# Edge-sort phase with fewer, wider Vector instructions (two-bank PSUM reads, pair-interleaved fields, batched records) and a four-deep output ring

A Trainium2 kernel in raw Bass, reviewed for correctness before it was run.

## The reference

~~~python
import numpy as np
import jax
import jax.numpy as jnp
def _softmax(x, axis=-1):
    return jax.nn.softmax(x, axis=axis)
def _gelu(x):
    return jax.nn.gelu(x, approximate=True)
def _silu(x):
    return jax.nn.silu(x)
def _sigmoid(x):
    return jax.nn.sigmoid(x)
def _layernorm(x, axis=-1, eps=1e-05):
    m = jnp.mean(x, axis=axis, keepdims=True)
    v = jnp.var(x, axis=axis, keepdims=True)
    return (x - m) / jnp.sqrt(v + eps)
def _scatter_add(tgt, idx, src, axis=0):
    return tgt.at[idx].add(src)
def _segment_sum(src, seg, n):
    return jax.ops.segment_sum(src, seg, n)
kernel_name = 'mk_gnn_ffn_d1_gnn_r8_060b37'
def setup_inputs(seed: int=0):
    np.random.seed(seed)
    _w = jnp.asarray
    def _rec_inputs():
        import jax
        import jax.numpy as jnp
        _gk = jax.random.key(seed)
        x = -0.0002117 + 1 * jax.random.normal(jax.random.fold_in(_gk, 1), (12500, 256), jnp.float32)
        _s = jax.random.randint(jax.random.fold_in(_gk, 2), (100000,), 0, 12500, jnp.int32)
        _d = jax.random.randint(jax.random.fold_in(_gk, 3), (100000,), 0, 12500, jnp.int32)
        _loop = jnp.arange(12500, dtype=jnp.int32)
        src = jnp.concatenate([_s, _d, _loop])
        dst = jnp.concatenate([_d, _s, _loop])
        _o = jnp.argsort(dst, stable=True)
        src = src[_o]
        dst = dst[_o]
        edge_weight = jax.random.uniform(jax.random.fold_in(_gk, 12), (212500,), jnp.float32, 0.0, 1)
        return (x, src, dst, edge_weight)
    x, src, dst, edge_weight = _rec_inputs()
    def _L0_gnn_setup():
        import jax, jax.numpy as jnp
        import numpy as np
        N_NODES = 12500
        N_EDGES = 400000
        IN_C = 256
        OUT_C = 256
        key = jax.random.key(seed)
        k1, k2, k3, k4, k5 = jax.random.split(key, 5)
        limit = float(np.sqrt(6.0 / (IN_C + OUT_C)))
        W = jax.random.uniform(k2, (IN_C, OUT_C), jnp.float32, -limit, limit)
        return {'x': jax.random.normal(k1, (N_NODES, IN_C), jnp.float32), 'W': W, 'bias': jnp.zeros((OUT_C,), jnp.float32), 'edge_row': jax.random.randint(k3, (N_EDGES,), 0, N_NODES, jnp.int32), 'edge_col': jax.random.randint(k4, (N_EDGES,), 0, N_NODES, jnp.int32), 'edge_val': jax.random.uniform(k5, (N_EDGES,), jnp.float32)}
    _L0_gnn_all = _L0_gnn_setup()
    _L0_gnn_in = {k: v for k, v in _L0_gnn_all.items() if k in ('W', 'bias')}
    del _L0_gnn_all
    def _L0_ffn_setup():
        import jax, jax.numpy as jnp
        import numpy as np
        E = 8
        K = 2
        D = 256
        H = 512
        DOUT = 256
        EPS = 1e-05
        key = jax.random.key(seed)
        ks = jax.random.split(key, 9)
        s = 0.02
        return {'x': jax.random.normal(ks[0], (4, 1024, D), jnp.float32), 'gamma': 1.0 + 0.05 * jax.random.normal(ks[1], (D,), jnp.float32), 'beta': 0.05 * jax.random.normal(ks[2], (D,), jnp.float32), 'Wr': 0.01 * jax.random.normal(ks[3], (D, E), jnp.float32), 'br': jnp.zeros((E,), jnp.float32), 'W1': s * jax.random.normal(ks[4], (E, D, H), jnp.float32), 'b1': s * jax.random.normal(ks[5], (E, H), jnp.float32), 'W2': s * jax.random.normal(ks[6], (E, H, DOUT), jnp.float32), 'b2': s * jax.random.normal(ks[7], (E, DOUT), jnp.float32)}
    _L0_ffn_all = _L0_ffn_setup()
    _L0_ffn_in = {k: v for k, v in _L0_ffn_all.items() if k in ('gamma', 'beta', 'Wr', 'br', 'W1', 'b1', 'W2', 'b2')}
    del _L0_ffn_all
    return {'x': x, 'src': src, 'dst': dst, 'edge_weight': edge_weight, 'L0_gnn_W': _L0_gnn_in['W'], 'L0_gnn_bias': _L0_gnn_in['bias'], 'L0_ffn_gamma': _L0_ffn_in['gamma'], 'L0_ffn_beta': _L0_ffn_in['beta'], 'L0_ffn_Wr': _L0_ffn_in['Wr'], 'L0_ffn_br': _L0_ffn_in['br'], 'L0_ffn_W1': _L0_ffn_in['W1'], 'L0_ffn_b1': _L0_ffn_in['b1'], 'L0_ffn_W2': _L0_ffn_in['W2'], 'L0_ffn_b2': _L0_ffn_in['b2']}
def reference(x, src, dst, edge_weight, L0_gnn_W, L0_gnn_bias, L0_ffn_gamma, L0_ffn_beta, L0_ffn_Wr, L0_ffn_br, L0_ffn_W1, L0_ffn_b1, L0_ffn_W2, L0_ffn_b2):
    import jax
    import jax.numpy as jnp
    def _L0_gnn_ref(x, W, bias, edge_row, edge_col, edge_val):
        import jax, jax.numpy as jnp
        import numpy as np
        N_NODES = 12500
        N_EDGES = 400000
        IN_C = 256
        OUT_C = 256
        h = x @ W
        msgs = h[edge_col] * edge_val[:, None]
        agg = jax.ops.segment_sum(msgs, edge_row, num_segments=N_NODES)
        return agg + bias
    def _L0_ffn_ref(x, gamma, beta, Wr, br, W1, b1, W2, b2):
        import jax, jax.numpy as jnp
        import numpy as np
        E = 8
        K = 2
        D = 256
        H = 512
        DOUT = 256
        EPS = 1e-05
        mu = jnp.mean(x, axis=-1, keepdims=True)
        var = jnp.mean(jnp.square(x - mu), axis=-1, keepdims=True)
        xn = (x - mu) * jax.lax.rsqrt(var + EPS) * gamma + beta
        logits = jnp.einsum('bsd,de->bse', xn, Wr) + br
        top_vals, top_idx = jax.lax.top_k(logits, K)
        w = jax.nn.softmax(top_vals, axis=-1)
        w_full = jnp.einsum('bsk,bske->bse', w, jax.nn.one_hot(top_idx, E, dtype=w.dtype))
        y = jnp.zeros(x.shape[:-1] + (DOUT,), x.dtype)
        for e in range(E):
            h = jax.nn.gelu(jnp.einsum('bsd,dh->bsh', xn, W1[e]) + b1[e], approximate=False)
            y_e = jnp.einsum('bsh,hd->bsd', h, W2[e]) + b2[e]
            y = y + y_e * w_full[..., e, None]
        return y
    x = x + _L0_gnn_ref(_layernorm(x, axis=-1), L0_gnn_W, L0_gnn_bias, src, dst, edge_weight)
    x = x + _L0_ffn_ref(_layernorm(x, axis=-1)[None], L0_ffn_gamma, L0_ffn_beta, L0_ffn_Wr, L0_ffn_br, L0_ffn_W1, L0_ffn_b1, L0_ffn_W2, L0_ffn_b2)[0]
    return x
_drawn_inputs = setup_inputs
def setup_inputs(seed=0):
    import zlib
    import numpy as np
    out = dict(_drawn_inputs(seed))
    spreads = {'L0_gnn_bias': (0.0, 0.1), 'L0_ffn_br': (0.0, 0.373)}
    factors = {'L0_ffn_gamma': 8.0,
     'L0_ffn_beta': 8.0,
     'L0_ffn_Wr': 3.777,
     'L0_ffn_W1': 2.729,
     'L0_ffn_b1': 31.643,
     'L0_ffn_b2': 8.0}
    for name, (base, spread) in spreads.items():
        noise = np.random.default_rng([zlib.crc32(name.encode()), seed]).standard_normal(out[name].shape)
        drawn = base * np.exp(spread * noise) if base else spread * noise
        out[name] = jnp.asarray(drawn.astype(out[name].dtype))
    for name, factor in factors.items():
        out[name] = (out[name] * factor).astype(out[name].dtype)
    return out
~~~

## The kernel before

This version passed the check below.

Parts that the change does not touch are left out, as marked.

~~~python
import concourse.bass as bass
from concourse import mybir
from contextlib import ExitStack
def gnn_moe_layer_kernel(
    nc: bass.Bass,
    x: bass.AP,
    src: bass.AP,
    dst: bass.AP,
    edge_weight: bass.AP,
    gnn_W: bass.AP,
    gnn_bias: bass.AP,
    gamma: bass.AP,
    beta: bass.AP,
    Wr: bass.AP,
    br: bass.AP,
    W1: bass.AP,
    b1: bass.AP,
    W2: bass.AP,
    b2: bass.AP,
    h_table: bass.AP,
    edge_list: bass.AP,
    out: bass.AP,
):
# ... lines 24 to 28 left out
    ALU = mybir.AluOpType
    ACT = mybir.ActivationFunctionType
    ds = bass.ds
    AX = mybir.AxisListType
    P = 128
    N, D = x.shape
    E = src.shape[0]
    NE, _, HID = W1.shape
    KD = D // P
    KH = HID // P
    NT = -(-N // P)
    PAD = NT * P - N
    EPS = 1e-5
    WSCALE = 64.0
    GC = 26
    NGRP = -(-E // (P * GC))
    CH = NGRP * GC
    COLS = E // P
    LEFT = E - COLS * P
    NBK = 4
    BC = CH // NBK
    BG = NGRP // NBK
    RUN = 8
    POS = 4096
    ROWS = POS // RUN
    Q = POS // P
    RQ = Q // RUN
    NF = 4
    BATCH = 4
    NB = NGRP // BATCH
    B1 = NT + 1
    HALF = NT // 2
    assert CH == NBK * BC and BC == BG * GC and BC <= 512 and GC % 2 == 0 and PAD > 0
    assert GC * P + NT * (RUN - 1) < POS and NT % 2 == 0 and NGRP % BATCH == 0 and LEFT > 0
    WORDS = 24
    LROWS = NGRP * ROWS
    NU = LROWS // P
    RU = 4
    RL = 8
    TR = 8
    KPER = WORDS // 4
    assert (LROWS + RU * P) * KPER <= edge_list.shape[0] and NU % RL == 0
    SB = 4
    NSET = NT // (2 * SB)
    NEX = NSET * NE
    NHC = NE * KH
    routed = [t for t in range(NT) if t % (2 * SB) >= SB or t >= 2 * SB * NSET]
    place_of = {t: j for j, t in enumerate(routed)}
    NR = len(routed)
    R0 = 2 * NR // 3
    parts = [R0, NR - R0]
    BLK = 2 * P
    RZ = 4
    RX = 4
    NBP = max(parts) + NE
    NBLK = [n + NE for n in parts]
    CPE = -(-max(parts) * P // BLK) + 1
    EROWS = CPE * BLK
    PROWS = NE * EROWS + BLK
    LAST = [routed[R0 - 1], routed[NR - 1]]
    ctx = ExitStack()
    with ctx:
        ctx.enter_context(nc.allow_non_contiguous_dma(reason="small constants, one element per row"))
        def sb(name, shape, dt):
            return ctx.enter_context(nc.sbuf_tensor(name, shape, dt))
        def sem(name):
            return ctx.enter_context(nc.semaphore(name))
        SIZE = {fp32: 4, fp16: 2, i32: 4, u32: 4, u16: 2}
# ... lines 97 to 176 left out
        wT = sb("wT", [P, P], fp32)
        rel = sb("rel", [P, RUN], fp16)
        UNIT = RUN * 2 * D
        TGT = 2 * RUN * P
        AREA = 2 * (RU * UNIT + TR * TGT + RUN * P + 4 * KD * SB * P + 4 * KH * SB * P) + 4 * (2 * SB * D + 4 * SB * P) + 4 * 6 * D
        area = sb("area", [P, AREA // 4], fp32)
        class Carve:
            def __init__(self, at=0):
                self.at = at
            def __call__(self, dt, *dims):
                n = SIZE[dt]
                for d in dims:
                    n *= d
# ... lines 190 to 192 left out
                if dt is not fp32:
                    a = a.bitcast(dt)
                if len(dims) == 1:
                    return a
                names = "abcde"[:len(dims)]
                return a.rearrange(f"p ({' '.join(names)}) -> p {' '.join(names)}",
                                   **{c: d for c, d in zip(names[1:], dims[1:])})
        node = Carve()
        stage = node(fp16, RU * UNIT)
        target = node(fp16, TR * TGT)
        equal = node(fp16, RUN // 2, P, 2)
        back = node.at
        acc = node(fp32, 2, SB, D)
# ... lines 206 to 211 left out
        zt = node(fp32, 4, D)
        blk = Carve()
        zin = blk(fp32, RZ, 2, D)
        zT32 = blk(fp32, KD, BLK)
        zTh = blk(fp16, 2, KD, BLK)
        zTl = blk(fp16, 2, KD, BLK)
        hc32 = blk(fp32, KH, BLK)
        hch = blk(fp16, 2, KH, BLK)
        hcl = blk(fp16, 2, KH, BLK)
        yo = blk(fp32, 2, 2, D)
        yg = blk(fp32, RX, 2, D)
        xr = blk(fp32, RX, D)
        ot = blk(fp32, 2, D)
        zero_b = blk(fp32, 2 * D)
        b2_f = blk(fp32, NE * D)
        b2_h = blk(fp16, NE * D)
        b2_z = blk(fp16, NE * D)
        assert blk.at <= back
        sort = Carve()
        src_i = sort(i32, CH)
        dst_i = sort(i32, CH)
        wgt = sort(fp32, CH)
        bucket_h = sort(fp16, CH)
        half_h = sort(fp16, CH)
        field = sort(fp16, NF, CH)
        at_masks = sort.at
        ohs = sort(fp16, 2, GC // 2, P, 2)
        rhs = sort(fp16, 2, GC // 2, NF, Q, 2)
        after = sort.at
        masks = Carve(at_masks)
        mask1 = masks(fp16, 4, CH)
        assert masks.at <= after
        masks = Carve(at_masks)
        mask2 = masks(fp16, 2, 2, CH)
        maskp = masks(u16, 2, CH)
        assert masks.at <= after
        scratch = Carve(at_masks)
        sh_b = scratch(i32, CH)
        sh_f = scratch(fp32, CH)
        bkt_b = scratch(i32, CH)
        tmp_b = scratch(i32, CH)
        assert scratch.at <= after
        carry = sort(fp16, CH)
        at_late = sort.at
        s_h = sort(fp16, CH)
        q_h = sort(fp16, CH)
        eqq = sort(fp16, 2, GC // 2, Q, 2)
# ... lines 259 to 296 left out
        first8 = sort(fp32, NGRP)
        coef = sort(fp16, NGRP, NF)
        base_c = sort(fp32, 1)
        base_b = sort(fp32, P)
# ... lines 301 to 304 left out
        fin_f = sort(fp32, NU)
        incl = src_i.bitcast(fp32)
        exc = dst_i.bitcast(fp32)
        posp = wgt
        pos_i = src_i
        pos_j = dst_i
        spent = Carve()
        low3 = spent(i32, BATCH, Q)
        bint = spent(i32, BATCH, Q)
        rown = spent(i32, BATCH, Q)
        where_f = spent(fp32, BATCH, RQ)
        cmp_h = spent(fp16, 2, ROWS)
        assert spent.at <= 4 * CH
        bank = [ctx.enter_context(nc.psum_tensor(f"bank{i}", [P, 512], fp32)) for i in range(8)]
        psA, psH, psY, psT, psM = bank[0], bank[2:6], [bank[1], bank[6]], bank[7][:, 0:2 * P], bank[7][:, 2 * P:4 * P]
        ps_lnT, ps_row = bank[6], bank[7]
        psR, psC = bank[7][:, 288:288 + NE], bank[7][:, 320:320 + NE]
        psZ = bank[0]
        zs = nc.dram_tensor("zs", (2 * PROWS, D), fp32).ap()
        ys = [nc.dram_tensor(f"ys{h}", (NBLK[h] * BLK, D), fp32).ap() for h in range(2)]
        z_rows = nc.dram_tensor("z_rows", (NR * P, D), fp32).ap()
        ps_cnt, ps_pos, ps_out, ps_dst, ps_tab = bank[0:4], bank[0:4], bank[4:6], bank[0:2], bank[4]
        ps_tab2 = bank[5]
        s_pad = sem("s_pad")
        s_edges = sem("s_edges")
# ... lines 330 to 435 left out
        s_yo = sem("s_yo")
        s_yst = sem("s_yst")
        s_yg = [sem(f"s_yg{i}") for i in range(RX)]
        s_xr = [sem(f"s_xr{i}") for i in range(RX)]
        s_part = sem("s_part")
        s_o = sem("s_o")
        s_ofin = [sem("s_ofin0"), sem("s_ofin1")]
        def reached(eng, s, value, gate=True):
            if isinstance(value, int):
                if value > 0:
                    eng.wait_ge(s, value)
                return
            eng.wait_ge(s, value)
            if gate:
                eng.sem_inc(s_gate, 1)
        NSMALL = 3 * KD + NHC + SB + 2
        OWN = 11
        OWN3 = OWN + 1
        OFFSET = float(POS // 2 + POS * (POS // 2))
        def rows_of(t):
            return min(P, N - t * P)
        step1 = {54 + 2 * k: k for k in range((NT - 54) // 2)}
        step2 = {i: len(step1) + i for i in range(NT // 2)}
        step3 = {g: len(step1) + len(step2) + g for g in range(NT + 1 - len(step1) - len(step2))}
        assert max(step3) < NGRP and max(step3.values()) == NT
        def out_rows(t):
            return out[t * P - PAD:(t + 1) * P - PAD, :]
        def part_of(j):
            return 0 if j < R0 else 1
# ... lines 465 to 468 left out
        NBL = sum(NBLK)
# ... lines 470 to 489 left out
        def _(sp):
# ... lines 491 to 541 left out
            for k in range(4):
                sp.wait_ge(s_scat[k], 16 * BATCH * RQ * (NB // 4))
            units = list_v.rearrange("(u p) w -> p u w", p=P)
            sp.dma_start(listed[:, 0:RU, :], units[:, 0:RU, :]).then_inc(s_list, 16)
# ... lines 546 to 559 left out
            def load_z(j):
                if j >= 4:
                    sp.wait_ge(s_put[j % 4], 32 * (j // 4))
                p = routed[j] % 2
                sp.wait_ge(s_zst[p], 16 * len([t for t in routed[:j + 1] if t % 2 == p]))
                sp.dma_start(zt[:, j % 4, :], z_rows[j * P:(j + 1) * P, :]).then_inc(s_zt[j % 4], 16)
            def load_block(n):
# ... lines 567 to 569 left out
                if m < RZ:
                    sp.wait_ge(s_fills[h], 16 * (NE + 1))
                    upto_j = R0 if h == 0 else NR
                    for k in range(4):
                        sp.wait_ge(s_put[k], 32 * len(range(k, upto_j, 4)))
                row = sp.value_load(row_i[0:1, h, m:m + 1], min_val=0, max_val=2 * PROWS - BLK)
                sp.dma_start(zin[:, n % RZ, :, :], zs[ds(row, BLK), :].rearrange("(a p) d -> p a d", p=P)).then_inc(
# ... lines 577 to 587 left out
            for n in range(RZ, NBL):
                for j in range(loaded, min(NR, loaded + 3)):
                    load_z(j)
                    if j == NR - 1:
                        fill_of(sp, 1)
                loaded = min(NR, loaded + 3)
                load_block(n)
        @block.gpsimd
        def _(pool):
            nc.gpsimd.memset(ident[:, :], 0.0).then_inc(s_const, 1)
            nc.gpsimd.memset(before_f[:, :], 1.0).then_inc(s_const, 1)
            nc.gpsimd.iota(iota_i[:, :], pattern=[[1, ROWS]], base=0, channel_multiplier=0).then_inc(s_const, 1)
            nc.gpsimd.iota(part_i[:, :, :], pattern=[[0, BATCH], [1, RQ]], base=0,
                           channel_multiplier=RQ).then_inc(s_const, 1)
            pool.wait_ge(s_const, 4)
            nc.gpsimd.affine_select(out=ident[:, :], in_=ident[:, :], compare_op=ALU.not_equal, fill=1.0,
                                    base=0, pattern=[[-1, P]], channel_multiplier=1).then_inc(s_const, 1)
            nc.gpsimd.affine_select(out=before_f[:, :], in_=before_f[:, :], compare_op=ALU.is_gt, fill=0.0,
                                    base=0, pattern=[[1, P]], channel_multiplier=-1).then_inc(s_const, 1)
            pool.wait_ge(s_cast, 2)
            nc.gpsimd.tensor_tensor(field[:, 3, :], wgt[:, :], field[:, 2, :], ALU.subtract).then_inc(s_wfield, 1)
            def low_rows(t):
                pool.wait_ge(s_hrow, t + 1)
                nc.gpsimd.tensor_tensor(hrow_hl[:, t % 2, D:2 * D], hrow[:, t % 2, :], hrow_hl[:, t % 2, 0:D],
                                        ALU.subtract).then_inc(s_hhl, 1)
            def low_weights(n):
                e, second = n // 2, n % 2
                hi = (w2h if second else w1h)[:, e, :, :].rearrange("p k n -> p (k n)")
                lo = (w2l if second else w1l)[:, e, :, :].rearrange("p k n -> p (k n)")
                pool.wait_ge(s_whi, n + 1)
                nc.gpsimd.tensor_tensor(lo, wstage[:, n % 2, :], hi, ALU.subtract).then_inc(s_wlo, 1)
            def scatter(B):
                pool.wait_ge(s_posted, B + 1)
                pool.wait_ge(s_wrec, B + 1)
                for j in range(BATCH):
                    for r in range(RQ):
                        pool.indirect_dma_start(
                            out=list_v,
# ... lines 626 to 663 left out
            for j in range(NR):
                pool.wait_ge(s_slot, j + 1)
                pool.wait_ge(s_zt[j % 4], 16 * ring_count(j, 4))
                for k in range(2):
                    pool.indirect_dma_start(
                        out=zs, out_offset=bass.IndirectOffsetOnAxis(ap=slot_i[:, j, k:k + 1], axis=0),
                        in_=zt[:, j % 4, :], in_offset=None).then_inc(s_put[j % 4], 16)
            for j in range(NR):
                if j == 0:
                    pool.wait_ge(s_backs, 2)
                    pool.wait_ge(s_yst, 16 * NBLK[0])
                if j == R0:
                    pool.wait_ge(s_yst, 16 * NBL)
                p = routed[j] % 2
                if j >= RX:
                    pool.wait_ge(s_o, j - RX + 1)
                pool.wait_ge(s_xst[p], 16 * len([t for t in routed[:j + 1] if t % 2 == p]))
                pool.dma_start(xr[:, j % RX, :], out_rows(routed[j])).then_inc(s_xr[j % RX], 16)
                for k in range(2):
                    pool.indirect_dma_start(
                        out=yg[:, j % RX, k, :], out_offset=None, in_=ys[part_of(j)],
                        in_offset=bass.IndirectOffsetOnAxis(ap=back_i[:, j, k:k + 1], axis=0)).then_inc(s_yg[j % RX], 16)
        @block.scalar
        def _(act):
            act.wait_ge(s_prep, 4)
            nc.scalar.activation(half_h[:, :], bkt_b[:, :], ACT.Copy).then_inc(s_cast, 1)
            nc.scalar.activation(field[:, 2, :], wgt[:, :], ACT.Copy).then_inc(s_cast, 1)
            act.wait_ge(s_prep, 7)
            nc.scalar.activation(field[:, 1, :], src_i[:, :], ACT.Copy).then_inc(s_cast, 1)
            act.wait_ge(s_prep, 8)
            nc.scalar.activation(field[:, 0, :], dst_i[:, :], ACT.Copy).then_inc(s_cast, 1)
            def norm(t):
                act.wait_ge(s_scale, 1 + t // HALF)
                act.wait_ge(s_xb[t % 3], 16 * (t // 3 + 1))
                if t >= 2:
                    act.wait_ge(s_lntr, t - 1)
                nc.scalar.activation(zb[t % 2][:, :], xb[:, t % 3, :], ACT.Identity, scale=rsa[:, t:t + 1],
                                     bias=nba[:, t:t + 1]).then_inc(s_zb, 1)
            def rows(k):
                if k >= 1:
                    t = k - 1
                    act.wait_ge(s_hmm, t + 1)
                    if t >= 2:
                        act.wait_ge(s_hhl, t - 1)
                        act.wait_ge(s_hst[t % 2], 16 * (t // 2))
                    nc.scalar.activation(hrow_hl[:, t % 2, 0:D], ps_row[:, 0:D], ACT.Copy)
                    nc.scalar.activation(hrow[:, t % 2, :], ps_row[:, 0:D], ACT.Copy).then_inc(s_hrow, 1)
                if k < NT:
                    act.wait_ge(s_lntr, k + 1)
                    if k >= 2:
                        act.wait_ge(s_hmm, k - 1)
                    nc.scalar.activation(lnt[:, k % 2, :], ps_lnT[:, 0:KD * P], ACT.Copy).then_inc(s_lnt, 1)
                if k + 1 < NT:
                    norm(k + 1)
# ... lines 718 to 732 left out
            def weights_of(B):
                act.wait_ge(s_posted, B + 1)
                if B >= 4:
                    act.wait_ge(s_scat[B % 4], 16 * BATCH * RQ * (B // 4))
                fields = ps_out[B % 2][:, :].rearrange("p (j f r k) -> p j f r k", j=BATCH, f=NF, r=RQ)
                parts = record[:, B % 4, :, :, :].rearrange("p j r w -> p (j r w)").bitcast(fp16).rearrange(
# ... lines 739 to 761 left out
            act.wait_ge(s_small, 16 * NSMALL)
            nc.scalar.activation(bias_hl[0:1, 0:D], bias_f[:, :], ACT.Copy).then_inc(s_bias, 1)
            def load_x(t):
                act.wait_ge(s_x1, t - 1)
# ... lines 766 to 798 left out
            def weights_T(c):
                act.wait_ge(s_wtr, c + 1)
                nc.scalar.activation(wT[:, :], psM[:, P:2 * P], ACT.Copy).then_inc(s_wT, 1)
            def store_set(c):
                act.wait_ge(s_yadd, SB * (quad(c * NE + NE - 1) + 1))
# ... lines 804 to 810 left out
            def store_routed(t):
                act.wait_ge(s_x1, t + 1)
                j = place_of[t]
                act.dma_start(out_rows(t), accr[:, t % 2, :]).then_inc(s_xst[t % 2], 16)
                act.wait_ge(s_z, t + 1)
                act.dma_start(z_rows[j * P:(j + 1) * P, :], zb[t % 2][:, :]).then_inc(s_zst[t % 2], 16)
# ... lines 817 to 834 left out
            store_set(NSET - 1)
            act.wait_ge(s_diffr, NR)
            nc.scalar.activation(ex_r[:, :], diff_r[:, :], ACT.Exp).then_inc(s_expr, 1)
            act.wait_ge(s_table, NSET)
# ... lines 839 to 857 left out
                act.wait_ge(s_yo, 2 * (n + 1))
                reached(act, s_yst, 16 * n)
                act.dma_start(ys[h][m * BLK:(m + 1) * BLK, :].rearrange("(a p) d -> p a d", p=P), yo[:, n % 2, :, :]).then_inc(
                    s_yst, 16)
            def store_out(j):
                act.wait_ge(s_o, j + 1)
                act.dma_start(out_rows(routed[j]), ot[:, j % 2, :]).then_inc(s_ofin[j % 2], 16)
            turned(0)
            for n in range(NBL):
                h, m = block_of(n)
                e = act.value_load(expert_i[0:1, h, m:m + 1], min_val=0, max_val=NE - 1)
                block_gelus(n, e, range(2))
                if n + 1 < NBL:
# ... lines 871 to 874 left out
                for j in combined_by(n - 1):
                    store_out(j)
            store_block(NBL - 1)
            for j in range(combined_before(NBL - 1), NR):
                store_out(j)
            act.wait_ge(s_ost, 16 * (NSET + 1))
            for k in range(2):
                act.wait_ge(s_ofin[k], 16 * len(range(k, NR, 2)))
        @block.vector
        def _(dve):
            nc.vector.memset(src_i[:, COLS:CH], N).then_inc(s_pad, 1)
            nc.vector.memset(dst_i[:, COLS:CH], 0).then_inc(s_pad, 1)
            nc.vector.memset(wgt[:, COLS:CH], 0.0).then_inc(s_pad, 1)
            nc.vector.memset(b2_t[:, :, :].rearrange("p q d -> p (q d)"), 0.0).then_inc(s_b2z, 1)
            nc.vector.memset(ones_f[:, :], 1.0)
# ... lines 890 to 977 left out
                    scales_of(0)
            moments_of(NT - 1)
            scales_of(1)
            def pair_masks(i):
                if i >= 2:
                    dve.wait_ge(s_place, NBK * (i - 1))
                    dve.wait_ge(s_kept, NBK * (i - 1))
                if i == 0:
                    dve.wait_ge(s_cnt, NT)
                    dve.wait_ge(s_cast, 4)
                nc.vector.tensor_scalar(mask2[:, i % 2, 0, :], bucket_h[:, :], float(2 * i), None, ALU.is_equal)
                nc.vector.tensor_scalar(mask2[:, i % 2, 1, :], bucket_h[:, :], float(2 * i + 1), float(POS),
                                        ALU.is_equal, ALU.mult).then_inc(s_mask2, 1)
                nc.vector.tensor_scalar(maskp[:, i % 2, :], half_h[:, :], float(i), None,
                                        ALU.is_equal).then_inc(s_mask2, 1)
            tabs = [0]
            def tab(ins):
                tabs[0] += 1
                ins.then_inc(s_tab, 1)
                dve.wait_ge(s_tab, tabs[0])
            cols = [slice(k * BC, (k + 1) * BC) for k in range(NBK)]
            pair_masks(0)
            dve.wait_ge(s_wfield, 1)
            nc.vector.memset(posp[:, :], 0.0)
            for k in range(NBK):
                ins = nc.vector.tensor_tensor_scan(incl[0:B1, cols[k]], reset[0:B1, :], ps_cnt[k][0:B1, 0:BC], 0.0,
                                                   ALU.mult, ALU.add)
            tab(ins)
            ends = incl.rearrange("p (g c) -> p g c", c=GC)[0:B1, :, GC - 1]
            tab(nc.vector.tensor_scalar(runs_i[0:B1, :], ends, float(RUN - 1), None, ALU.add))
            tab(nc.vector.tensor_scalar(runs_i[0:B1, :], runs_i[0:B1, :], 3, None, ALU.logical_shift_right))
            nc.vector.tensor_copy(runs_h[0:B1, :], runs_i[0:B1, :]).then_inc(s_runs, 1)
            for k in range(NBK):
                ins = nc.vector.tensor_tensor(exc[0:B1, cols[k]], incl[0:B1, cols[k]], ps_cnt[k][0:B1, 0:BC],
                                              ALU.subtract)
            tab(ins)
            dve.wait_ge(s_firsts, 1)
            nc.vector.tensor_copy(first[0:B1, :], ps_tab[0:B1, 0:NGRP])
            tab(nc.vector.tensor_scalar(first8[0:B1, :], ps_tab[0:B1, 0:NGRP], float(RUN), float(-POS // 2), ALU.mult,
                                        ALU.add))
            for k in range(NBK):
                nc.vector.tensor_tensor(
                    carry[0:B1, cols[k]].rearrange("p (g c) -> p g c", c=GC),
# ... lines 1021 to 1059 left out
                nc.vector.tensor_scalar(free_i[:, RU:RU + NU], fin_f[:, :], lo_r[:, B1:B1 + 1], None,
                                        ALU.min).then_inc(s_tables, 1)
            for i in range(NT // 2):
                if i + 1 < NT // 2:
                    pair_masks(i + 1)
                dve.wait_ge(s_mask2, 2 * (i + 1))
                for k in range(NBK):
                    dve.wait_ge(s_place, NBK * i + k + 1)
                    nc.vector.copy_predicated(posp[:, cols[k]], maskp[:, i % 2, cols[k]],
                                              ps_pos[k][:, 0:BC]).then_inc(s_kept, 1)
                if i == 2:
                    totals()
                if i == 5:
                    bases()
                if i == 8:
                    places()
            dve.wait_ge(s_kept, NBK * (NT // 2))
            nc.vector.tensor_scalar(sh_f[:, :], bucket_h[:, :], 12.0, None, ALU.mult)
            tab(nc.vector.tensor_scalar(pos_i[:, :], posp[:, :], OFFSET, None, ALU.add))
            tab(nc.vector.scalar_tensor_tensor(sh_b[:, :], half_h[:, :], -24.0, sh_f[:, :], ALU.mult, ALU.add))
            tab(nc.vector.tensor_tensor(pos_i[:, :], pos_i[:, :], sh_b[:, :], ALU.logical_shift_right))
            nc.vector.tensor_scalar(pos_j[:, :], pos_i[:, :], 5, P - 1, ALU.logical_shift_right, ALU.bitwise_and)
            tab(nc.vector.tensor_scalar(pos_i[:, :], pos_i[:, :], Q - 1, None, ALU.bitwise_and))
# ... lines 1083 to 1085 left out
            def build(g):
                h, c = g % 2, slice(g * GC, (g + 1) * GC)
                if g >= 2:
                    dve.wait_ge(s_spread, g - 1)
                two = q_h[:, c].rearrange("p (j e) -> p j e", e=2).unsqueeze(2)
                nc.vector.tensor_tensor(
                    eqq[:, h, :, :, :], pair_no[:, 0:Q, :].unsqueeze(1).to_broadcast([P, GC // 2, Q, 2]),
                    two.to_broadcast([P, GC // 2, Q, 2]), ALU.is_equal).then_inc(s_eqq, 1)
                two = s_h[:, c].rearrange("p (j e) -> p j e", e=2).unsqueeze(2)
                nc.vector.tensor_tensor(
                    ohs[:, h, :, :, :], pair_no[:, :, :].unsqueeze(1).to_broadcast([P, GC // 2, P, 2]),
                    two.to_broadcast([P, GC // 2, P, 2]), ALU.is_equal)
                nc.vector.tensor_scalar(cmp_h[0:B1, h, :], run_no[0:B1, :], first[0:B1, g:g + 1], None, ALU.is_ge)
                dve.wait_ge(s_eqq, g + 1)
                for f in range(NF):
                    two = field[:, f, c].rearrange("p (j e) -> p j e", e=2).unsqueeze(2)
                    ins = nc.vector.tensor_tensor(
                        rhs[:, h, :, f, :, :], eqq[:, h, :, :, :], two.to_broadcast([P, GC // 2, Q, 2]), ALU.mult)
                ins.then_inc(s_build, 1)
            posts = [0]
            def post(ins):
                posts[0] += 1
                ins.then_inc(s_post, 1)
                dve.wait_ge(s_post, posts[0])
            def records(B):
                dve.wait_ge(s_spread, BATCH * (B + 1))
                if B >= 4:
                    dve.wait_ge(s_scat[B % 4], 16 * BATCH * RQ * (B // 4))
                got = ps_out[B % 2][:, :].rearrange("p (j f q) -> p j f q", j=BATCH, f=NF)
                rec = record[:, B % 4, :, :, :]
                dest = ps_dst[B % 2][:, 0:BATCH * RQ * NF].rearrange("p (j r f) -> p j r f", j=BATCH, r=RQ)
                nc.vector.scalar_tensor_tensor(where_f[:, :, :], dest[:, :, :, 0], 256.0, part_i[:, :, :],
                                               ALU.mult, ALU.add)
                post(nc.vector.tensor_copy(bint[:, :, :], got[:, :, 1, :]))
                nc.vector.tensor_tensor(didx[B % 4][:, :, :], where_f[:, :, :], dest[:, :, :, 1], ALU.add)
                nc.vector.tensor_scalar(rown[:, :, :], bint[:, :, :], 3, None, ALU.logical_shift_right)
                post(nc.vector.tensor_scalar(low3[:, :, :], bint[:, :, :], 7, None, ALU.bitwise_and))
                for j in range(BATCH):
                    nc.vector.tensor_tensor(
                        rec[:, j, :, 0:RUN].bitcast(i32), got[:, j, 0, :].rearrange("p (r k) -> p r k", r=RQ),
                        low3[:, j, :].rearrange("p (r k) -> p r k", r=RQ), ALU.add)
                    ins = nc.vector.tensor_tensor(
                        rec[:, j, :, RUN:2 * RUN], rown[:, j, :].rearrange("p (r k) -> p r k", r=RQ),
                        dest[:, j, :, 2].unsqueeze(2).to_broadcast([P, RQ, RUN]), ALU.add)
                ins.then_inc(s_posted, 1)
            for g in range(NGRP):
                build(g)
                if g % BATCH == 0 and g > 0:
                    records(g // BATCH - 1)
            records(NB - 1)
            def target_rows(u, t):
# ... lines 1137 to 1140 left out
                reached(dve, s_list, 16 * (u + 1), gate=False)
                nc.vector.tensor_scalar(rel[:, :], listed_f[:, ds(at + RUN, RUN)], tile_no[:, ds(t, 1)], None,
                                        ALU.subtract).then_inc(s_rel, 1)
                reached(dve, s_rel, i + 1, gate=False)
                nc.vector.tensor_tensor(
                    equal[:, :, :, :], pair_no[:, :, :].unsqueeze(1).to_broadcast([P, RUN // 2, P, 2]),
                    rel[:, :].rearrange("p (j e) -> p j e", e=2).unsqueeze(2).to_broadcast([P, RUN // 2, P, 2]),
                    ALU.is_equal).then_inc(s_eq, 1)
                reached(dve, s_eq, i + 1, gate=False)
# ... lines 1150 to 1209 left out
            def x_low(t):
                q, c = t % (2 * SB), t // (2 * SB)
                dve.wait_ge(s_xTh, t + 1)
                nc.vector.tensor_tensor(xTl[:, c % 2, :, q * P:(q + 1) * P], xT[t % 2][:, :, :],
                                        xTh[:, c % 2, :, q * P:(q + 1) * P], ALU.subtract).then_inc(s_xTl, 1)
            def top2(t):
                dense = t not in place_of
# ... lines 1217 to 1225 left out
            def differences(c):
                nc.vector.tensor_tensor(diff[:, :], mx[:, :, 1], mx[:, :, 0], ALU.subtract).then_inc(s_diff, 1)
                nc.vector.tensor_copy(ixf[:, :, :], ix[:, :, 0:2]).then_inc(s_fin, 1)
                dve.wait_ge(s_fin, 8 * c + 1)
# ... lines 1230 to 1246 left out
            def h_low(i):
                for m in range(KH):
                    dve.wait_ge(s_hh, i * KH + m + 1)
                    nc.vector.tensor_tensor(hl[:, i % 2, m, :], h32[:, m, :], hh[:, i % 2, m, :],
                                            ALU.subtract).then_inc(s_hl, 1)
            def half_bank(q):
                return psY[q // 2][:, (q % 2) * D:(q % 2 + 1) * D]
# ... lines 1254 to 1271 left out
            def choose(t):
                j = place_of[t]
                nc.vector.tensor_tensor(diff_r[:, j:j + 1], mxr[:, 1:2], mxr[:, 0:1], ALU.subtract).then_inc(s_diffr, 1)
                route(nc.vector.tensor_copy(ixrf[:, j, :], ixr[:, 0:2]))
                route(nc.vector.tensor_tensor(eqr[:, :, :], iota8[:, 0:2, :],
# ... lines 1277 to 1361 left out
            nc.vector.tensor_tensor(bias_hl[0:1, D:2 * D], bias_f[:, :], bias_hl[0:1, 0:D],
                                    ALU.subtract).then_inc(s_bias, 1)
            b2_all = b2_t[:, :, :].rearrange("p q d -> p (q d)")
            nc.vector.tensor_scalar(b2_all, b2_all, WSCALE, None, ALU.mult).then_inc(s_bias, 1)
# ... lines 1366 to 1384 left out
            nc.vector.tensor_copy(b2_z[0:1, :], b2_h[0:1, :])
            nc.vector.tensor_tensor(b2_z[32:33, :], b2_f[32:33, :], b2_h[32:33, :], ALU.subtract).then_inc(s_rest, 1)
            def z_parts(n):
                dve.wait_ge(s_zT, n + 1)
                nc.vector.tensor_copy(zTh[:, n % 2, :, :], zT32[:, :, :]).then_inc(s_zTh, 1)
                dve.wait_ge(s_zTh, n + 1)
                nc.vector.tensor_tensor(zTl[:, n % 2, :, :], zT32[:, :, :], zTh[:, n % 2, :, :],
                                        ALU.subtract).then_inc(s_zTl, 1)
            def block_low(n, k):
                dve.wait_ge(s_bh, KH * n + 2 * k + 2)
                m = slice(2 * k, 2 * k + 2)
                nc.vector.tensor_tensor(hcl[:, n % 2, m, :], hc32[:, m, :], hch[:, n % 2, m, :],
                                        ALU.subtract).then_inc(s_bl, 1)
            def block_rows(n, a):
                dve.wait_ge(s_by, 2 * n + a + 1)
                reached(dve, s_yst, 16 * (n - 1))
                nc.vector.tensor_copy(yo[:, n % 2, a, :], psY[a][:, 0:D]).then_inc(s_yo, 1)
            def combine(j):
                dve.wait_ge(s_yg[j % RX], 32 * ring_count(j, RX))
                dve.wait_ge(s_xr[j % RX], 16 * ring_count(j, RX))
                if j >= 2:
                    dve.wait_ge(s_ofin[j % 2], 16 * (j // 2))
                nc.vector.scalar_tensor_tensor(ot[:, j % 2, :], yg[:, j % RX, 0, :], tw_r[:, j, 0:1], xr[:, j % RX, :],
                                               ALU.mult, ALU.add).then_inc(s_part, 1)
                dve.wait_ge(s_part, j + 1)
                nc.vector.scalar_tensor_tensor(ot[:, j % 2, :], yg[:, j % RX, 1, :], tw_r[:, j, 1:2], ot[:, j % 2, :],
                                               ALU.mult, ALU.add).then_inc(s_o, 1)
            z_parts(0)
            for n in range(NBL):
                block_low(n, 0)
                if n >= 1:
                    block_rows(n - 1, 0)
# ... lines 1417 to 1423 left out
            for a in range(2):
                block_rows(NBL - 1, a)
            for j in range(combined_before(NBL), NR):
                combine(j)
        @block.tensor
        def _(pe):
# ... lines 1430 to 1449 left out
            for b in range(NT):
                pe.wait_ge(s_mask1, b + 1)
                for k in range(NBK):
                    ins = nc.tensor.matmul(ps_cnt[k][0:B1, 0:BC], pick[:, NT - b:NT - b + B1],
                                           mask1[:, b % 4, k * BC:(k + 1) * BC], start=(b == 0), stop=(b == NT - 1))
                ins.then_inc(s_cnt, 1)
                if b in step1:
# ... lines 1457 to 1460 left out
            for i in range(NT // 2):
                pe.wait_ge(s_mask2, 2 * i + 1)
                for k in range(NBK):
                    cols = slice(k * BC, (k + 1) * BC)
                    if i == 0:
                        pe.wait_ge(s_carry, k + 1)
                    else:
                        pe.wait_ge(s_kept, NBK * (i - 1) + k + 1)
                    for e in range(2):
                        nc.tensor.matmul(ps_pos[k][:, 0:BC], before_h[:, :], mask2[:, i % 2, e, cols], start=(e == 0),
                                         stop=False)
                    nc.tensor.matmul(ps_pos[k][:, 0:BC], weigh[0:NT, i:i + 1].to_broadcast([NT, P]), carry[0:NT, cols],
                                     start=False, stop=True).then_inc(s_place, 1)
                if i == 3:
                    pe.wait_ge(s_sums, 1)
# ... lines 1476 to 1485 left out
                rows_of_h(step2[i])
            for g in range(NGRP):
                h, B, j = g % 2, g // BATCH, g % BATCH
                pe.wait_ge(s_build, g + 1)
                if g == 0:
                    pe.wait_ge(s_tables, 1)
                    pe.wait_ge(s_kept, NBK * (NT // 2))
                if j == 0 and B >= 2:
                    pe.wait_ge(s_wrec, B - 1)
                for c in range(GC):
                    nc.tensor.matmul(ps_out[B % 2][:, j * NF * Q:(j + 1) * NF * Q], ohs[:, h, c // 2, :, c % 2],
                                     rhs[:, h, c // 2, :, :, c % 2].rearrange("p f q -> p (f q)"), start=(c == 0),
                                     stop=(c == GC - 1))
                for r in range(RQ):
                    at = (j * RQ + r) * NF
                    ins = nc.tensor.matmul(ps_dst[B % 2][:, at:at + NF],
                                           cmp_h[0:B1, h, :].rearrange("p (s r) -> p s r", r=RQ)[:, :, r],
                                           coef[0:B1, g, :], start=True, stop=True)
                ins.then_inc(s_spread, 1)
# ... lines 1505 to 1680 left out
_INS = ["x", "src", "dst", "edge_weight", "L0_gnn_W", "L0_gnn_bias", "L0_ffn_gamma", "L0_ffn_beta", "L0_ffn_Wr",
        "L0_ffn_br", "L0_ffn_W1", "L0_ffn_b1", "L0_ffn_W2", "L0_ffn_b2"]
def kernel(**inputs):
# ... lines 1684 to 1689 left out
    for name in _INS:
        a = _np.ascontiguousarray(inputs[name])
        arrays[f"in_{name}_dram"] = a
        args.append(nc.dram_tensor(f"in_{name}_dram", a.shape, _mybir.dt.from_np(a.dtype), kind="ExternalInput").ap())
    f32 = _mybir.dt.float32
    rows, cols = inputs["x"].shape
    h_table = nc.dram_tensor("h_table", (rows, 2 * cols), _mybir.dt.float16).ap()
    edge_list = nc.dram_tensor("edge_list", (66 * 4096, 4), f32).ap()
    out = nc.dram_tensor("out_0_dram", (rows, cols), f32, kind="ExternalOutput").ap()
# ... lines 1699 to 1702 left out
~~~

## The change

The change cuts the number of Vector instructions in the sorting phase of the GNN/MoE layer. The four edge fields are stored interleaved by column pair, so that one `tensor_tensor` builds the whole `rhs` of a group. Banks 0 to 3 become two two-bank PSUM tensors, so that one `copy_predicated` takes the positions from two banks, and the record words of a batch are written by two instructions rather than eight. The final combine gets a ring of `RX` output buffers in place of two, so that stores overlap more.

~~~diff
--- before.py
+++ after.py
@@ -179,8 +179,10 @@
         UNIT = RUN * 2 * D
         TGT = 2 * RUN * P
         AREA = 2 * (RU * UNIT + TR * TGT + RUN * P + 4 * KD * SB * P + 4 * KH * SB * P) + 4 * (2 * SB * D + 4 * SB * P) + 4 * 6 * D
         area = sb("area", [P, AREA // 4], fp32)
+        def by_two(a):
+            return a.rearrange("p (j e) -> p j e", e=2)
         class Carve:
             def __init__(self, at=0):
                 self.at = at
             def __call__(self, dt, *dims):
@@ -220,9 +222,9 @@
         hcl = blk(fp16, 2, KH, BLK)
         yo = blk(fp32, 2, 2, D)
         yg = blk(fp32, RX, 2, D)
         xr = blk(fp32, RX, D)
-        ot = blk(fp32, 2, D)
+        ot = blk(fp32, RX, D)
         zero_b = blk(fp32, 2 * D)
         b2_f = blk(fp32, NE * D)
         b2_h = blk(fp16, NE * D)
         b2_z = blk(fp16, NE * D)
@@ -232,9 +234,9 @@
         dst_i = sort(i32, CH)
         wgt = sort(fp32, CH)
         bucket_h = sort(fp16, CH)
         half_h = sort(fp16, CH)
-        field = sort(fp16, NF, CH)
+        field = sort(fp16, CH // 2, NF, 2)
         at_masks = sort.at
         ohs = sort(fp16, 2, GC // 2, P, 2)
         rhs = sort(fp16, 2, GC // 2, NF, Q, 2)
         after = sort.at
@@ -314,9 +316,11 @@
         rown = spent(i32, BATCH, Q)
         where_f = spent(fp32, BATCH, RQ)
         cmp_h = spent(fp16, 2, ROWS)
         assert spent.at <= 4 * CH
-        bank = [ctx.enter_context(nc.psum_tensor(f"bank{i}", [P, 512], fp32)) for i in range(8)]
+        twin = [ctx.enter_context(nc.psum_tensor(f"twin{i}", [P, 2, 512], fp32)) for i in range(2)]
+        bank = [twin[i // 2][:, i % 2, :] for i in range(4)]
+        bank += [ctx.enter_context(nc.psum_tensor(f"bank{i}", [P, 512], fp32)) for i in range(4, 8)]
         psA, psH, psY, psT, psM = bank[0], bank[2:6], [bank[1], bank[6]], bank[7][:, 0:2 * P], bank[7][:, 2 * P:4 * P]
         ps_lnT, ps_row = bank[6], bank[7]
         psR, psC = bank[7][:, 288:288 + NE], bank[7][:, 320:320 + NE]
         psZ = bank[0]
@@ -438,9 +442,9 @@
         s_yg = [sem(f"s_yg{i}") for i in range(RX)]
         s_xr = [sem(f"s_xr{i}") for i in range(RX)]
         s_part = sem("s_part")
         s_o = sem("s_o")
-        s_ofin = [sem("s_ofin0"), sem("s_ofin1")]
+        s_ofin = [sem(f"s_ofin{i}") for i in range(RX)]
         def reached(eng, s, value, gate=True):
             if isinstance(value, int):
                 if value > 0:
                     eng.wait_ge(s, value)
@@ -604,9 +608,9 @@
                                     base=0, pattern=[[-1, P]], channel_multiplier=1).then_inc(s_const, 1)
             nc.gpsimd.affine_select(out=before_f[:, :], in_=before_f[:, :], compare_op=ALU.is_gt, fill=0.0,
                                     base=0, pattern=[[1, P]], channel_multiplier=-1).then_inc(s_const, 1)
             pool.wait_ge(s_cast, 2)
-            nc.gpsimd.tensor_tensor(field[:, 3, :], wgt[:, :], field[:, 2, :], ALU.subtract).then_inc(s_wfield, 1)
+            nc.gpsimd.tensor_tensor(field[:, :, 3, :], by_two(wgt), field[:, :, 2, :], ALU.subtract).then_inc(s_wfield, 1)
             def low_rows(t):
                 pool.wait_ge(s_hrow, t + 1)
                 nc.gpsimd.tensor_tensor(hrow_hl[:, t % 2, D:2 * D], hrow[:, t % 2, :], hrow_hl[:, t % 2, 0:D],
                                         ALU.subtract).then_inc(s_hhl, 1)
@@ -686,13 +690,13 @@
         @block.scalar
         def _(act):
             act.wait_ge(s_prep, 4)
             nc.scalar.activation(half_h[:, :], bkt_b[:, :], ACT.Copy).then_inc(s_cast, 1)
-            nc.scalar.activation(field[:, 2, :], wgt[:, :], ACT.Copy).then_inc(s_cast, 1)
+            nc.scalar.activation(field[:, :, 2, :], by_two(wgt), ACT.Copy).then_inc(s_cast, 1)
             act.wait_ge(s_prep, 7)
-            nc.scalar.activation(field[:, 1, :], src_i[:, :], ACT.Copy).then_inc(s_cast, 1)
+            nc.scalar.activation(field[:, :, 1, :], by_two(src_i), ACT.Copy).then_inc(s_cast, 1)
             act.wait_ge(s_prep, 8)
-            nc.scalar.activation(field[:, 0, :], dst_i[:, :], ACT.Copy).then_inc(s_cast, 1)
+            nc.scalar.activation(field[:, :, 0, :], by_two(dst_i), ACT.Copy).then_inc(s_cast, 1)
             def norm(t):
                 act.wait_ge(s_scale, 1 + t // HALF)
                 act.wait_ge(s_xb[t % 3], 16 * (t // 3 + 1))
                 if t >= 2:
@@ -860,9 +864,9 @@
                 act.dma_start(ys[h][m * BLK:(m + 1) * BLK, :].rearrange("(a p) d -> p a d", p=P), yo[:, n % 2, :, :]).then_inc(
                     s_yst, 16)
             def store_out(j):
                 act.wait_ge(s_o, j + 1)
-                act.dma_start(out_rows(routed[j]), ot[:, j % 2, :]).then_inc(s_ofin[j % 2], 16)
+                act.dma_start(out_rows(routed[j]), ot[:, j % RX, :]).then_inc(s_ofin[j % RX], 16)
             turned(0)
             for n in range(NBL):
                 h, m = block_of(n)
                 e = act.value_load(expert_i[0:1, h, m:m + 1], min_val=0, max_val=NE - 1)
@@ -877,10 +881,10 @@
             store_block(NBL - 1)
             for j in range(combined_before(NBL - 1), NR):
                 store_out(j)
             act.wait_ge(s_ost, 16 * (NSET + 1))
-            for k in range(2):
-                act.wait_ge(s_ofin[k], 16 * len(range(k, NR, 2)))
+            for k in range(RX):
+                act.wait_ge(s_ofin[k], 16 * len(range(k, NR, RX)))
         @block.vector
         def _(dve):
             nc.vector.memset(src_i[:, COLS:CH], N).then_inc(s_pad, 1)
             nc.vector.memset(dst_i[:, COLS:CH], 0).then_inc(s_pad, 1)
@@ -980,9 +984,9 @@
             scales_of(1)
             def pair_masks(i):
                 if i >= 2:
                     dve.wait_ge(s_place, NBK * (i - 1))
-                    dve.wait_ge(s_kept, NBK * (i - 1))
+                    dve.wait_ge(s_kept, 2 * (i - 1))
                 if i == 0:
                     dve.wait_ge(s_cnt, NT)
                     dve.wait_ge(s_cast, 4)
                 nc.vector.tensor_scalar(mask2[:, i % 2, 0, :], bucket_h[:, :], float(2 * i), None, ALU.is_equal)
@@ -994,8 +998,10 @@
             def tab(ins):
                 tabs[0] += 1
                 ins.then_inc(s_tab, 1)
                 dve.wait_ge(s_tab, tabs[0])
+            def by_bank(a, w):
+                return a[:, 2 * w * BC:2 * (w + 1) * BC].rearrange("p (k c) -> p k c", k=2)
             cols = [slice(k * BC, (k + 1) * BC) for k in range(NBK)]
             pair_masks(0)
             dve.wait_ge(s_wfield, 1)
             nc.vector.memset(posp[:, :], 0.0)
@@ -1062,19 +1068,19 @@
             for i in range(NT // 2):
                 if i + 1 < NT // 2:
                     pair_masks(i + 1)
                 dve.wait_ge(s_mask2, 2 * (i + 1))
-                for k in range(NBK):
-                    dve.wait_ge(s_place, NBK * i + k + 1)
-                    nc.vector.copy_predicated(posp[:, cols[k]], maskp[:, i % 2, cols[k]],
-                                              ps_pos[k][:, 0:BC]).then_inc(s_kept, 1)
+                for w in range(2):
+                    dve.wait_ge(s_place, NBK * i + 2 * w + 2)
+                    nc.vector.copy_predicated(by_bank(posp, w), by_bank(maskp[:, i % 2, :], w),
+                                              twin[w][:, :, 0:BC]).then_inc(s_kept, 1)
                 if i == 2:
                     totals()
                 if i == 5:
                     bases()
                 if i == 8:
                     places()
-            dve.wait_ge(s_kept, NBK * (NT // 2))
+            dve.wait_ge(s_kept, 2 * (NT // 2))
             nc.vector.tensor_scalar(sh_f[:, :], bucket_h[:, :], 12.0, None, ALU.mult)
             tab(nc.vector.tensor_scalar(pos_i[:, :], posp[:, :], OFFSET, None, ALU.add))
             tab(nc.vector.scalar_tensor_tensor(sh_b[:, :], half_h[:, :], -24.0, sh_f[:, :], ALU.mult, ALU.add))
             tab(nc.vector.tensor_tensor(pos_i[:, :], pos_i[:, :], sh_b[:, :], ALU.logical_shift_right))
@@ -1096,13 +1102,13 @@
                     ohs[:, h, :, :, :], pair_no[:, :, :].unsqueeze(1).to_broadcast([P, GC // 2, P, 2]),
                     two.to_broadcast([P, GC // 2, P, 2]), ALU.is_equal)
                 nc.vector.tensor_scalar(cmp_h[0:B1, h, :], run_no[0:B1, :], first[0:B1, g:g + 1], None, ALU.is_ge)
                 dve.wait_ge(s_eqq, g + 1)
-                for f in range(NF):
-                    two = field[:, f, c].rearrange("p (j e) -> p j e", e=2).unsqueeze(2)
-                    ins = nc.vector.tensor_tensor(
-                        rhs[:, h, :, f, :, :], eqq[:, h, :, :, :], two.to_broadcast([P, GC // 2, Q, 2]), ALU.mult)
-                ins.then_inc(s_build, 1)
+                pairs = slice(g * GC // 2, (g + 1) * GC // 2)
+                nc.vector.tensor_tensor(
+                    rhs[:, h, :, :, :, :], eqq[:, h, :, :, :].unsqueeze(2).to_broadcast([P, GC // 2, NF, Q, 2]),
+                    field[:, pairs, :, :].unsqueeze(3).to_broadcast([P, GC // 2, NF, Q, 2]),
+                    ALU.mult).then_inc(s_build, 1)
             posts = [0]
             def post(ins):
                 posts[0] += 1
                 ins.then_inc(s_post, 1)
@@ -1119,16 +1125,14 @@
                 post(nc.vector.tensor_copy(bint[:, :, :], got[:, :, 1, :]))
                 nc.vector.tensor_tensor(didx[B % 4][:, :, :], where_f[:, :, :], dest[:, :, :, 1], ALU.add)
                 nc.vector.tensor_scalar(rown[:, :, :], bint[:, :, :], 3, None, ALU.logical_shift_right)
                 post(nc.vector.tensor_scalar(low3[:, :, :], bint[:, :, :], 7, None, ALU.bitwise_and))
-                for j in range(BATCH):
-                    nc.vector.tensor_tensor(
-                        rec[:, j, :, 0:RUN].bitcast(i32), got[:, j, 0, :].rearrange("p (r k) -> p r k", r=RQ),
-                        low3[:, j, :].rearrange("p (r k) -> p r k", r=RQ), ALU.add)
-                    ins = nc.vector.tensor_tensor(
-                        rec[:, j, :, RUN:2 * RUN], rown[:, j, :].rearrange("p (r k) -> p r k", r=RQ),
-                        dest[:, j, :, 2].unsqueeze(2).to_broadcast([P, RQ, RUN]), ALU.add)
-                ins.then_inc(s_posted, 1)
+                nc.vector.tensor_tensor(
+                    rec[:, :, :, 0:RUN].bitcast(i32), got[:, :, 0, :].rearrange("p j (r k) -> p j r k", r=RQ),
+                    low3[:, :, :].rearrange("p j (r k) -> p j r k", r=RQ), ALU.add)
+                nc.vector.tensor_tensor(
+                    rec[:, :, :, RUN:2 * RUN], rown[:, :, :].rearrange("p j (r k) -> p j r k", r=RQ),
+                    dest[:, :, :, 2].unsqueeze(3).to_broadcast([P, BATCH, RQ, RUN]), ALU.add).then_inc(s_posted, 1)
             for g in range(NGRP):
                 build(g)
                 if g % BATCH == 0 and g > 0:
                     records(g // BATCH - 1)
@@ -1401,14 +1405,14 @@
                 nc.vector.tensor_copy(yo[:, n % 2, a, :], psY[a][:, 0:D]).then_inc(s_yo, 1)
             def combine(j):
                 dve.wait_ge(s_yg[j % RX], 32 * ring_count(j, RX))
                 dve.wait_ge(s_xr[j % RX], 16 * ring_count(j, RX))
-                if j >= 2:
-                    dve.wait_ge(s_ofin[j % 2], 16 * (j // 2))
-                nc.vector.scalar_tensor_tensor(ot[:, j % 2, :], yg[:, j % RX, 0, :], tw_r[:, j, 0:1], xr[:, j % RX, :],
+                if j >= RX:
+                    dve.wait_ge(s_ofin[j % RX], 16 * (j // RX))
+                nc.vector.scalar_tensor_tensor(ot[:, j % RX, :], yg[:, j % RX, 0, :], tw_r[:, j, 0:1], xr[:, j % RX, :],
                                                ALU.mult, ALU.add).then_inc(s_part, 1)
                 dve.wait_ge(s_part, j + 1)
-                nc.vector.scalar_tensor_tensor(ot[:, j % 2, :], yg[:, j % RX, 1, :], tw_r[:, j, 1:2], ot[:, j % 2, :],
+                nc.vector.scalar_tensor_tensor(ot[:, j % RX, :], yg[:, j % RX, 1, :], tw_r[:, j, 1:2], ot[:, j % RX, :],
                                                ALU.mult, ALU.add).then_inc(s_o, 1)
             z_parts(0)
             for n in range(NBL):
                 block_low(n, 0)
@@ -1464,9 +1468,9 @@
                     cols = slice(k * BC, (k + 1) * BC)
                     if i == 0:
                         pe.wait_ge(s_carry, k + 1)
                     else:
-                        pe.wait_ge(s_kept, NBK * (i - 1) + k + 1)
+                        pe.wait_ge(s_kept, 2 * (i - 1) + k // 2 + 1)
                     for e in range(2):
                         nc.tensor.matmul(ps_pos[k][:, 0:BC], before_h[:, :], mask2[:, i % 2, e, cols], start=(e == 0),
                                          stop=False)
                     nc.tensor.matmul(ps_pos[k][:, 0:BC], weigh[0:NT, i:i + 1].to_broadcast([NT, P]), carry[0:NT, cols],
@@ -1488,9 +1492,9 @@
                 h, B, j = g % 2, g // BATCH, g % BATCH
                 pe.wait_ge(s_build, g + 1)
                 if g == 0:
                     pe.wait_ge(s_tables, 1)
-                    pe.wait_ge(s_kept, NBK * (NT // 2))
+                    pe.wait_ge(s_kept, 2 * (NT // 2))
                 if j == 0 and B >= 2:
                     pe.wait_ge(s_wrec, B - 1)
                 for c in range(GC):
                     nc.tensor.matmul(ps_out[B % 2][:, j * NF * Q:(j + 1) * NF * Q], ohs[:, h, c // 2, :, c % 2],
~~~

## The check

The check is the build for the chip, then a run in the instruction-level simulator with its race detector on. The run must end, and the outputs must be finite and agree with the reference within bounds. The ways it can end:

A. it passes
B. a data race: two accesses to the same memory (SBUF, PSUM or DRAM) that nothing orders, a PSUM bank conflict among them
C. a semaphore race: a wait that different increments can meet, or an increment or clear that is not ordered with a wait and can change what the wait sees
D. deadlock or hang: instructions wait on each other for ever, whether the build finds the cycle, the simulator stops, or the run times out
E. NaN or inf turns up in an output or on the way
F. wrong values: finite, but they differ from the reference by more than the check allows
G. a read of memory that was never written or still holds another tile's data, or an access out of bounds
H. the build refuses the kernel: no space, an operand or instruction that the hardware rules do not allow, or a check of the builder such as low-precision accumulation
I. the chip stops the program with an error

## The review, before the run

Sizes used: NT = 98, CH = 1664, GC = 26, NGRP = 64, BC = 416, NBK = 4, Q = 32, NF = 4, RX = 4, NR = 50.

**`s_kept` and `s_place`.** Vector now adds 2 to `s_kept` per trip.
- PE trip i, bank k waits for `2 * (i - 1) + k // 2 + 1`. Banks 0 and 1 therefore wait for copy w=0 of trip i-1, and banks 2 and 3 for w=1. Those are exactly the copies that read them.
- Vector waits for `NBK * i + 2 * w + 2`, so both banks of the twin are finished before it reads.
- `pair_masks(i)` waits for `2 * (i - 1)`, which covers every copy of trips 0 to i-2. Those are the last readers of that half of `maskp`.
- The final waits are 98 = 2·49 on both engines.
- Trip 48 has no `pair_masks` ahead of it, but `s_place` carries the order of `posp` through PE's own wait on `s_kept`.
- Each semaphore is raised by one in-order engine. No cycle appears at trips 0, 1 or 48.

**PSUM.** Two `[P, 2, 512]` tensors and four single banks make eight banks. Each matmul output stays within one bank at 416 columns. A Vector read across two banks is allowed on trn2 (Trainium skill, "Advanced Engine Details and Errata"). While Vector reads twin 0, PE can only be in twin 1 or in banks 4 to 7. `bank[0..3]` are now access patterns instead of handles, and every visible use slices them in a way that works for both.

**`by_bank`.** w=0 gives columns 0 to 831 and w=1 gives 832 to 1663. Split by k=2 they match banks 2w and 2w+1.

**`field` layout.** Edge column 2j+e sits at `[j, f, e]`. In group g, `pairs` is 13g to 13g+12. PE's `rhs[:, h, c // 2, :, :, c % 2]` then picks column 26g+c, so the values are unchanged. The tensor keeps its size, so later offsets in `sort` stay.

Pool writes field 3 while ACT may be writing fields 1 and 0, and these are now interleaved every 16 bytes. The bytes are disjoint. The old code already has strided slices of this kind in `xTh[:, c % 2, :, q * P:(q + 1) * P]`, apparently read and written for different q with no tight order, which suggests that footprints are taken exactly. `s_cast` 4 and `s_wfield` 1 still precede every use.

**The wide `tensor_tensor` in `build`: the place that deserves the least trust.** Its shape has four free dims, 13×4×32×2. The Trainium skill's "DVE: scalar operands, raw-bit mode…" page gives tensor-tensor three 3-D patterns. Each operand does fold to at most three:
- `rhs` is contiguous, so it folds to one dim.
- `eqq` has steps 64, 0, 2, 1 and folds to (13, 4 at step 0, 64).
- `field` has steps 8, 2, 0, 1 and folds to (52 at step 2, 32 at step 0, 2).

The new layout is what makes `field` fold. The old one had a step of CH between fields and would not. The instruction builds only if adjacent dims are folded per operand before the limit is applied, and no visible line proves that.

**Records.** All operands are `[P, 4, 4, 8]`, three free dims, with one PSUM input each. The last instruction raises `s_posted`, and in-order completion covers the one before it.

**Output ring.** `combine(j)` waits for `16 * (j // RX)` on `s_ofin[j % RX]`, which means that store j-4 has landed. At most one store per semaphore is in flight, since store j needs `s_o`. The final counts `len(range(k, NR, RX))` are 13, 13, 12, 12 and sum to 50. Two more semaphores are needed. The full list is not visible, but nothing suggests that two more do not fit.

**Space and aliasing.** `back` is 32768+32768+2048 = 67584 bytes. `blk` grows from 63488 to 65536, so the assert holds. In 4096-byte `target` slots, `zero_b` stays in slot 3, `b2_f` moves to 4 and 5, `b2_h` to 6 and `b2_z` to 7. These are the slots they touched before or fewer, so existing ordering still covers them. `ot` newly reaches slot 3, but it is written only in the late combine.

**Numerics.** The products and roundings are the same. Nothing uninitialised is read.

Chances: A 0.74, B 0.04, C 0.01, D 0.03, E 0.01, F 0.03, G 0.01, H 0.12, I 0.01.

Forecast: A

## The result

The version passed the check. It also gave the right result on a Trainium2 chip.

## Which parts matter

Each of these was run through the same check:

- the change without its part at lines 690 to 882 (from `nc.scalar.activation(field[:, 2, :], wgt[:, :], ACT.Copy).then_inc(s_c`) of the kernel before: was refused by the build ("AssertionError: activation free size mismatch: AP[0] has 8 elements per partition, AP[1] has 1664 elements per partition /   line 1703, in kernel: gnn_moe_layer_kernel(nc, *args, h_table, edge_list, out) /   line 690, in gnn_moe_layer_kernel: @block.scalar")
- the change without its part at lines 984 to 1069 (from `dve.wait_ge(s_kept, NBK * (i - 1))`) of the kernel before: failed with a data race ("PsumBankConflict: PSUM bank conflict (core 0): PE WRITE(twin0) and the earlier DVE READ(twin0) both use PSUM bank 1, partitions 0-31, and nothing orders them: the earlier instruction is DVE instruction #391 and engine PE is only synchronized with DVE instructions through #390. Two engines may not access one 2048-byte PSUM bank within the same 32-partition quadrant at the same time, reads included and whether or not their bytes overlap (here partitions 0-127 on DVE and 0-127 on PE): the bank is one single-ported RAM per partition and the hardware does not")

## Why

**Positions: PE fills four banks, Vector reads them two at a time.** Each copy raises `s_kept` once, so a trip adds 2. PE waits for `2 * (i - 1) + k // 2 + 1` before it writes bank k of trip i.

At i = 1 the four waits are 1, 1, 2, 2. Copy 1 reads banks 0 and 1, and copy 2 reads banks 2 and 3, so each wait covers the copy that read that bank.

In the other direction `dve.wait_ge(s_place, NBK * i + 2 * w + 2)` holds a copy until the second bank of its pair is done. PE raises `s_place` in bank order, so the first bank is done too.

A run decides how much this rests on both sides changing together. Without the part at lines 984 to 1069, Vector copies bank by bank and raises `s_kept` four times a trip, while PE still counts two. Its wait at i = 1, k = 1 is 1, which only says that bank 0 has been read; bank 1's copy is raise 2. The detector reported a `PsumBankConflict` on bank 1, with PE synchronised only through #390 while the reader was #391. That fits the count.

The opposite slip would hang (not run). Suppose PE kept `NBK * (i - 1) + k + 1` with the wide copies. In PE's order the wait at i = 1, k = 3 stands before the matmuls of that bank and asks for 4. The fourth raise is trip 1's w = 1 copy. In Vector's order that copy stands behind a wait for `s_place` 8, which only those matmuls raise.

**Mask buffers.** `dve.wait_ge(s_kept, 2 * (i - 1))` covers all copies of trips 0 to i-2, the last readers of that half of `maskp`. The closing waits of 98 equal 2 × 49 raises.

**The field layout.** Column 2j+e now lies at `[j, f, e]`, and PE reads pair c // 2, element c % 2, so group g still meets column 26g+c. All writers had to move with the allocation. A run without the part at lines 690 to 882 was refused: `field[:, 2, :]` then names 4 × 2 = 8 elements against 1664. The slip is loud because the shapes differ. That run stopped there, so it says nothing of the output-store lines in the same part.

**The wide multiply.** It has four free dims, 13 × 4 × 32 × 2. With the interleaved layout, `field` steps 8, 2, 0, 1 and `eqq` steps 64, 0, 2, 1, and each folds to three dims. The build took it and the values came out right. Whether the builder folds dims or accepts four is not settled. With fields CH apart, `field` would not fold; that form was not run.

**Records.** The last of the two instructions raises `s_posted`, as the last of eight did before, so ACT's wait of B + 1 is unchanged.

**The output ring.** `combine(j)` waits for `16 * (j // RX)` on `s_ofin[j % RX]`, which is every earlier store from that slot. The final counts are 13, 13, 12 and 12, in sum 50. A `% 2` left on one engine would break it (not run).

**Space.** `blk` reaches 65536 bytes against `back` at 67584.

## On a chip

The race detector judges order for the simulated program, while the Trainium skill's "PSUM — Partial Sum Buffer" page says that on silicon colliding readers can get wrong data near the edge of the overlap even without the error. This version also gave the right result on a Trainium2 chip, which covers the two-bank reads and the wide multiply in that run. Speed is shown by nothing here.

## The review in hindsight

The forecast was right. The deciding step was the count of `s_kept`: "Banks 0 and 1 therefore wait for copy w=0 of trip i-1, and banks 2 and 3 for w=1." The run with the Vector part left out confirms that this pairing carries the order, since the conflict appears on bank 1, where the counts first part.

The largest doubt, 0.12 on a refusal by the build, went to the four-dim multiply. Folding each operand by its steps was the proper check, and the review said openly that no visible line proved the builder's rule.

One step was weak. That writes to interleaved fields are judged by exact footprint was argued from `xTh` with "apparently". The pass agrees with the conclusion, but that argument was a guess from partly shown code.

## What to carry to other kernels

When one wide instruction replaces several that each raised a semaphore, recount every wait on that semaphore on all engines, and write out the values for the first trip after the start. A consumer that still raises per bank, against a producer that counts per pair, passes the first bank and races on the second. When a buffer's layout changes, list every writer and reader by index order; here a stale index was refused only because its element count differed. A wider access pattern should be folded by its steps, operand by operand, before it is trusted to build.
